# A change to a kernel

A Trainium2 kernel in raw Bass. Each change is traced through the code before it is run; then its result is given, and at the end why.

## The inputs

From the reference program:

~~~python
kernel_name = 'mk_gps_d1_gnn_r8_7035f7'
~~~

The reference program's inputs, by name, type and shape:

~~~text
x: float32 [6250, 256]
src: int32 [100000]
dst: int32 [100000]
edge_type_8: int32 [100000]
L0_gnn_bases: float32 [2, 30, 256, 256]
L0_gnn_coeffs: float32 [2, 8, 30]
L0_gnn_self_loops: float32 [2, 256, 256]
L0_mix_wq: float32 [256, 256]
L0_mix_bq: float32 [256]
L0_mix_wk: float32 [256, 256]
L0_mix_bk: float32 [256]
L0_mix_wv: float32 [256, 256]
L0_mix_bv: float32 [256]
L0_mix_wo: float32 [256, 256]
L0_mix_bo: float32 [256]
L0_ffn_router_w: float32 [32, 256]
L0_ffn_router_b: float32 [32]
L0_ffn_W1: float32 [32, 256, 64]
L0_ffn_b1: float32 [32, 64]
L0_ffn_W2: float32 [32, 64, 256]
L0_ffn_b2: float32 [32, 256]
~~~

## The kernel

This version passes the check below. Parts that the changes do not touch are left out, as marked.

~~~python
from contextlib import ExitStack
import numpy as np
import concourse.bass as bass
from concourse import mybir
F32 = mybir.dt.float32
F32R = mybir.dt.float32r
BF16 = mybir.dt.bfloat16
I32 = mybir.dt.int32
ALU = mybir.AluOpType
ACT = mybir.ActivationFunctionType
AX = mybir.AxisListType
ds = bass.ds
P = 128
N, D = 6250, 256
NB = -(-N // P)
NP = NB * P
LAST = N - (NB - 1) * P
H2 = D // P
NE = 100000
NT = -(-NE // P)
R = 8
NBASE = 30
RW = R + 1
TPG = 4
NG = -(-NT // TPG)
NTP = NG * TPG
RG = 8
ROW = D + 4
SKIP = 1 << 20
XS, XG = 16, 4
WARM = 44
HD = 32
E, HID = 32, 64
MAXT = (NP + E * (P - 1)) // P
EPS = 1e-5
PAD_DST = 8 * N
assert MAXT % XS == 0
def take(eng, sem, n=1):
    eng.wait_ge(sem, n)
    eng.sem_inc(sem, -n)
class Scope:
    def __init__(self, nc, ctx, tag):
        self.nc, self.ctx, self.tag = nc, ctx, tag
    def sb(self, name, shape, dt=F32):
        return self.ctx.enter_context(self.nc.sbuf_tensor(f"{self.tag}_{name}", shape, dt))
    def ps(self, name, shape, dt=F32):
        return self.ctx.enter_context(self.nc.psum_tensor(f"{self.tag}_{name}", shape, dt))
    def sem(self, name):
        return self.nc.alloc_semaphore(f"{self.tag}_{name}")
def blocks_in_twos(eng, step):
    step(0, 0, False)
    with eng.Fori(0, NB // 2) as i:
        step(i * 2 + 1, 1, True)
        step(i * 2 + 2, 0, True)
class Shared:
    def __init__(self, nc, ctx):
        s = Scope(nc, ctx, "g")
        self.xT = s.sb("xT", [P, H2, NP])
        self.dst = s.sb("dst", [P, NTP + TPG])
        self.idx = s.sb("idx", [P, NTP], I32)
        self.bound = s.sb("bound", [1, P], I32)
        self.reuse = s.sb("reuse", [1, NG - RG], I32)
        self.iota = s.sb("iota", [P, P])
        self.ident = s.sb("ident", [P, P])
        self.zero = s.sb("zero", [P, P], BF16)
        self.blockno = s.sb("blockno", [P, NB + 1])
        self.dinv = s.sb("dinv", [P, NB])
        self.e_in, self.bi_out, self.bound_in, self.scattered = (s.sem(n) for n in ("e_in", "bi_out", "bound_in", "scattered"))
        self.landed = [[s.sem(f"landed{l}_{j}") for j in range(RG)] for l in range(2)]
        self.landed_back = [s.sem(f"landed_back{j}") for j in range(RG)]
        self.dve_own = s.sem("dve_own")
        self.xT_ps, self.xT_ok = s.sem("xT_ps"), s.sem("xT_ok")
        self.moved = [s.sem(f"moved{k}") for k in range(2)]
        self.agg_sems = {n: s.sem(n) for n in ("slot_ok", "groups_in", "gate", "ring_ok", "agg_ok", "agg_free",
                                               *(f"oh_ok{t}" for t in range(TPG)), *(f"oh_free{t}" for t in range(TPG)))}
        dram = lambda name, shape, dt: nc.dram_tensor(name, shape, dt).ap()
        self.table = [dram(f"table{l}", (NP * RW, D), F32) for l in range(2)]
        self.wrel = dram("wrel", (2 * R, D * D), F32)
        self.bounds = dram("bounds", (P,), I32)
        self.base = dram("base", (NP, D), F32)
        self.bucket = dram("bucket", (MAXT * P, ROW), F32)
def prepare(nc, g, a):
    G = 7
    NL = NB // G
    IC = 8
    NS = D // 4 // IC
    HALVES = [slice(0, IC * D // 2), slice(IC * D // 2, IC * D)]
    with ExitStack() as ctx:
# ... lines 89 to 95 left out
        srci = s.sb("srci", [P, NTP], I32)
        dl = s.sb("dl", [P, NTP], I32)
        before = s.sb("before", [P, NG - 1])
        b128i = s.sb("b128i", [P, 1], I32)
        b128 = s.sb("b128", [P, 1])
        bf = s.sb("bf", [P, 1])
        bi = s.sb("bi", [P, 1], I32)
        iti = s.sb("iti", [P, P], I32)
        bni = s.sb("bni", [P, NB + 1], I32)
        uio = s.sb("uio", [1, NG - RG], I32)
        ush = s.sb("ush", [1, NG - RG], I32)
        idi = s.sb("idi", [P, P], I32)
        cf = s.sb("cf", [4 * NBASE, 2, 4 * R])
        bs = s.sb("bs", [4 * NBASE, 2, IC * D])
        wst = s.sb("wst", [4 * R, 2, IC * D])
        pT = s.ps("pT", [P, G, H2 * P])
        pw = s.ps("pw", [4 * R, IC * D])
        x_in, x_pad, io, const_ok = (s.sem(n) for n in ("x_in", "x_pad", "io", "const_ok"))
        e_in, bi_out, bound_in = g.e_in, g.bi_out, g.bound_in
        dve_own = g.dve_own
# ... lines 116 to 135 left out
        def _(eng):
            eng.dma_start(xs[:, 0:G, :],
                          a["x"][0:G * P, :].rearrange("(b p) d -> p b d", p=P)).then_inc(x_in, 16)
            eng.dma_start(xs[:, G:NB - 1, :],
                          a["x"][G * P:(NB - 1) * P, :].rearrange("(b p) d -> p b d", p=P)).then_inc(x_in, 16)
            eng.wait_ge(x_pad, 1)
            eng.dma_start(xs[0:LAST, NB - 1, :], a["x"][(NB - 1) * P:N, :]).then_inc(x_in, 16)
            eng.wait_ge(cf_zero, 1)
            for l in range(2):
                for q in range(4):
                    eng.dma_start(cf[q * NBASE:(q + 1) * NBASE, l, q * R:(q + 1) * R],
                                  a["L0_gnn_coeffs"][l]).then_inc(cf_in, 16)
            def load(l, c, k):
                take(eng, bs_free)
                for q in range(4):
                    eng.dma_start(bs[q * NBASE:(q + 1) * NBASE, k, :],
                                  bases[l][q, :, ds(c * (IC * D), IC * D)]).then_inc(bs_in[k], 16)
            steps(eng, load, lambda c: None)
        @block.gpsimd
        def _(eng):
            eng.memset(xs[:, NB - 1, :], 0.0).then_inc(x_pad, 1)
            eng.memset(cf[:, :, :], 0.0).then_inc(cf_zero, 1)
            eng.iota(iti[:, :], [[1, P]], base=0, channel_multiplier=0).then_inc(io, 1)
            eng.iota(bni[:, :], [[P, NB + 1]], base=0, channel_multiplier=0).then_inc(io, 1)
            eng.iota(b128i[:, :], [[1, 1]], base=0, channel_multiplier=P).then_inc(io, 1)
            eng.iota(uio[:, :], [[1, NG - RG]], base=1, channel_multiplier=0).then_inc(io, 1)
            eng.iota(idi[:, :], [[-1, P]], base=0, channel_multiplier=1).then_inc(io, 1)
            eng.dma_start(dsti[:, :], a["dst"]).then_inc(e_in, 16)
            eng.dma_start(eti[:, :], a["edge_type_8"]).then_inc(e_in, 16)
            eng.dma_start(srci[:, :], a["src"]).then_inc(e_in, 16)
            eng.dma_start(dl[:, :], a["dst"][P - 1:P, :].to_broadcast([P, NTP])).then_inc(e_in, 16)
            eng.wait_ge(bi_ok, 1)
            eng.dma_start(g.bounds.rearrange("(p c) -> p c", c=1), bi[:, :]).then_inc(bi_out, 16)
            eng.wait_ge(bi_out, 16)
            eng.dma_start(g.bound[:, :], g.bounds.rearrange("(a w) -> a w", a=1)).then_inc(bound_in, 16)
            eng.wait_ge(bound_in, 16)
        @block.vector
        def _(eng):
            def seq(ins):
                ins.then_inc(dve_own, 1)
                take(eng, dve_own)
            eng.sem_inc(xT_psfree, 1)
            eng.sem_inc(xn_free, 1)
            eng.wait_ge(io, 5)
            nc.vector.memset(g.zero[:, :], 0.0)
            nc.vector.tensor_copy(g.iota[:, :], iti[:, :])
            nc.vector.tensor_copy(g.blockno[:, :], bni[:, :])
            seq(nc.vector.tensor_copy(b128[:, :], b128i[:, :]))
            nc.vector.tensor_scalar(g.ident[:, :], idi[:, :], 0.0, None, ALU.is_equal).then_inc(const_ok, 1)
            def norm(c):
                xg = xs[:, ds(c * G, G), :]
                spread = lambda k: st[:, k, :].unsqueeze(2).to_broadcast([P, G, D])
                seq(nc.vector.tensor_reduce(st[:, 0, :], xg, AX.X, ALU.add))
# ... lines 189 to 191 left out
                seq(nc.vector.tensor_reduce(st[:, 0, :], sq[:, :, :], AX.X, ALU.add))
                nc.vector.tensor_scalar(st[:, 2, :], st[:, 0, :], 1.0 / D, EPS, ALU.mult, ALU.add).then_inc(var_ok, 1)
                take(eng, std_ok)
                seq(nc.vector.reciprocal(st[:, 1, :], st[:, 3, :]))
# ... lines 196 to 199 left out
            steps(eng, lambda l, c, k: None, norm)
            eng.wait_ge(e_in, 64)
            nc.vector.tensor_copy(g.dst[:, 0:NTP], dsti[:, :])
            nc.vector.scalar_tensor_tensor(out=g.idx[:, :], in0=srci[:, :], scalar=float(RW), in1=eti[:, :],
                                           op0=ALU.mult, op1=ALU.add)
            last = dl[:, TPG - 1:(NG - 1) * TPG:TPG]
            seq(nc.vector.tensor_scalar(before[:, :], last, b128[:, 0:1], None, ALU.is_lt))
            seq(nc.vector.tensor_reduce(bf[:, :], before[:, :], AX.X, ALU.add))
            nc.vector.tensor_copy(bi[:, :], bf[:, :]).then_inc(bi_ok, 1)
            seq(nc.vector.tensor_scalar(ush[:, :], dl[0:1, TPG - 1:(NG - RG) * TPG:TPG], 7, None, ALU.logical_shift_right))
            seq(nc.vector.tensor_tensor(g.reuse[:, :], ush[:, :], uio[:, :], ALU.add))
        @block.tensor
        def _(eng):
            def weights(l, c, k):
                take(eng, bs_in[k], 64)
                for half in HALVES:
                    take(eng, w_psfree)
                    for n in range(half.start, half.stop, 512):
                        mm = nc.tensor.matmul(pw[:, n:n + 512], cf[:, l, :], bs[:, k, n:n + 512], start=True, stop=True)
                    mm.then_inc(w_ps, 1)
            def norm(c):
                take(eng, xn_ok)
                take(eng, xT_psfree)
                for j in range(G):
                    for h in range(H2):
                        mm = nc.tensor.transpose(pT[:, j, h * P:(h + 1) * P], xn[:, j, h * P:(h + 1) * P], g.ident[:, :])
                mm.then_inc(xT_ps, 1)
            eng.wait_ge(const_ok, 1)
            eng.wait_ge(cf_in, 128)
            steps(eng, weights, norm)
        @block.scalar
        def _(eng):
            def weights(l, c, k):
                take(eng, w_out[k], 64)
                for half in HALVES:
                    take(eng, w_ps)
                    nc.scalar.copy(wst[:, k, half], pw[:, half]).then_inc(w_sb, 1)
                    if half is HALVES[1]:
                        eng.sem_inc(bs_free, 1)
                    take(eng, w_sb)
                    eng.sem_inc(w_psfree, 1)
                for q in range(4):
                    eng.dma_start(g.wrel[l * R:(l + 1) * R, ds(c * (IC * D) + q * (D * D // 4), IC * D)],
                                  wst[q * R:(q + 1) * R, k, :]).then_inc(w_out[k], 16)
            def norm(c):
# ... lines 245 to 248 left out
                for j in range(G):
                    ins = nc.scalar.copy(g.xT[:, :, ds(c * (G * P) + j * P, P)],
                                         pT[:, j, :].rearrange("p (h n) -> p h n", h=H2))
                ins.then_inc(xT_psfree, 1)
            eng.sem_inc(w_psfree, 2)
            eng.sem_inc(bs_free, 2)
# ... lines 255 to 259 left out
def attention(nc, g, a):
    with ExitStack() as ctx:
# ... lines 262 to 286 left out
        with ExitStack() as c1:
# ... lines 288 to 292 left out
            def _(eng):
                eng.dma_start(wkv[:, :, 0:D], mat("L0_mix_wk")).then_inc(load, 16)
                eng.dma_start(wkv[:, :, D:2 * D], mat("L0_mix_wv")).then_inc(load, 16)
                eng.dma_start(bkv[:, 0:D], row("L0_mix_bk")).then_inc(load, 16)
                eng.dma_start(bkv[:, D:2 * D], row("L0_mix_bv")).then_inc(load, 16)
                eng.dma_start(wq[:, :, :], mat("L0_mix_wq")).then_inc(load, 16)
                eng.dma_start(wo[:, :, :], mat("L0_mix_wo")).then_inc(load, 16)
                eng.dma_start(bo[:, :], row("L0_mix_bo")).then_inc(load, 16)
                eng.dma_start(bq[:, :], a["L0_mix_bq"]).then_inc(load, 16)
                eng.wait_ge(zrow_ok, 2)
                eng.dma_start(g.bucket.rearrange("(t p) d -> p t d", p=P),
                              zrow[:, :].unsqueeze(1).to_broadcast([P, MAXT, ROW])).then_inc(zeroed, 16)
                eng.wait_ge(zeroed, 16)
                eng.wait_ge(load, 128)
            @block.gpsimd
            def _(eng):
                nc.gpsimd.memset(zrow[:, :], 0.0).then_inc(zrow_ok, 1)
                eng.wait_ge(zrow_ok, 1)
                nc.gpsimd.memset(zrow[:, D:D + 1].bitcast(I32), SKIP).then_inc(zrow_ok, 1)
                def copy(b, k):
                    take(eng, cut_free)
                    nc.gpsimd.tensor_copy(cut[:, k, :, :], g.xT[:, :, ds(b * P, P)]).then_inc(cut_ok, 1)
                eng.sem_inc(cut_free, 2)
                with eng.Fori(0, NB // 2) as i:
                    copy(i * 2, 0)
                    copy(i * 2 + 1, 1)
                copy(NB - 1, 0)
            @block.tensor
            def _(eng):
                def project(b, k):
                    take(eng, p_free)
                    take(eng, cut_ok)
                    for h in range(H2):
                        mm = nc.tensor.matmul(pk[:, k, :], cut[:, k, h, :], wkv[:, h, :],
                                              start=(h == 0), stop=(h == H2 - 1))
                    mm.then_inc(p_ok, 1)
                def outer(k, first=False, last=False):
                    rows = LAST if last else P
                    take(eng, kf_ok)
                    for h in range(H2):
                        mm = nc.tensor.matmul(pkv[:, h, 0:P + 2], kf[0:rows, k, h * P:(h + 1) * P], vb[0:rows, k, h, :],
                                              start=first, stop=last, skip_group_check=True)
                    mm.then_inc(kv_done if last else kf_free, 1)
                eng.wait_ge(load, 128)
                project(0, 0)
                project(1, 1)
                project(2, 0)
                outer(0, first=True)
                with eng.Fori(0, (NB - 3) // 2) as i:
                    for u in range(2):
                        project(i * 2 + 3 + u, 1 - u)
                        outer(1 - u)
                outer(1)
                outer(0, last=True)
            @block.vector
            def _(eng):
                def seq(ins):
                    ins.then_inc(dve_own, 1)
                    take(eng, dve_own)
                def front(k):
                    take(eng, p_ok)
                    eng.sem_inc(cut_free, 1)
                    take(eng, kf_free)
                    nc.vector.tensor_tensor(kt[:, k, :], pk[:, k, 0:D], bkv[:, 0:D], ALU.add).then_inc(kt_ok, 1)
                    nc.vector.tensor_tensor(vb[:, k, :, 0:P], pk[:, k, D:2 * D].rearrange("p (h n) -> p h n", h=H2),
                                            bkv[:, D:2 * D].rearrange("p (h n) -> p h n", h=H2), ALU.add).then_inc(p_free, 1)
# ... lines 359 to 381 left out
            def _(eng):
                def block_k(k):
                    take(eng, kt_ok)
                    nc.scalar.activation(ke[:, k, :], kt[:, k, :], ACT.Exp)
                    nc.scalar.activation(kr[:, k, :], kt[:, k, :], ACT.Relu).then_inc(er_ok, 1)
                with eng.Fori(0, NB // 2):
                    block_k(0)
                    block_k(1)
                block_k(0)
        with ExitStack() as c2:
            queries_and_messages(nc, g, a, c2, wq, wo, bq, bo, kvd, ksd)
CHUNKS = [(n, min(n + 512, RW * D)) for n in range(0, RW * D, 512)]
# ... lines 394 to 401 left out
    def __init__(self, nc, s, g, l):
        self.nc, self.g, self.l = nc, g, l
        self.wr = s.sb("wr", [P, H2, RW, D])
        self.rows = s.sb("rows", [P, 2, RW * D])
        self.pm = s.ps("pm", [P, len(CHUNKS), 512])
        self.chunk_ok, self.chunk_free, self.rows_ok = s.sem("chunk_ok"), s.sem("chunk_free"), s.sem("rows_ok")
        self.stored = [s.sem(f"stored{k}") for k in range(2)]
    def multiply(self, eng, xT, first=0, end=len(CHUNKS)):
# ... lines 410 to 417 left out
    def multiply_split(self, eng, x, w, first=0, end=len(CHUNKS)):
# ... lines 419 to 435 left out
    def begin(self, eng):
        eng.sem_inc(self.chunk_free, len(CHUNKS))
        for k in range(2):
            eng.sem_inc(self.stored[k], 16)
    def end(self, eng):
        for k in range(2):
            eng.wait_ge(self.stored[k], 16)
# ... lines 443 to 449 left out
def queries_and_messages(nc, g, a, ctx, wq, wo, bq, bo, kvd, ksd):
# ... lines 451 to 476 left out
    def _(eng):
        load_weights(eng, g, a, m.wr, 0, load)
        def load_x(b, k, rows=P):
            take(eng, xb_free)
            eng.dma_start(xb[0:rows, k, :], a["x"][ds(b * P, rows), :]).then_inc(xb_in[k], 16)
        def store(b, k):
            take(eng, ob_ok)
            eng.dma_start(g.base[ds(b * P, P), :], ob[:, k, :]).then_inc(ob_out[k], 16)
        eng.sem_inc(xb_free, 2)
        load_x(0, 0)
        load_x(1, 1)
        with eng.Fori(0, NB // 2 - 1) as i:
            for k in range(2):
                store(i * 2 + k, k)
                load_x(i * 2 + 2 + k, k)
        store(NB - 3, 0)
        load_x(NB - 1, 0, LAST)
        store(NB - 2, 1)
        store(NB - 1, 0)
        for k in range(2):
            eng.wait_ge(ob_out[k], 16)
    @block.gpsimd
    def _(eng):
        def step(b, k, prev):
            take(eng, cut_free)
            nc.gpsimd.tensor_copy(cut[:, k, :, :], g.xT[:, :, ds(b * P, P)]).then_inc(cut_ok, 1)
        eng.sem_inc(cut_free, 2)
        blocks_in_twos(eng, step)
    @block.tensor
    def _(eng):
        def project():
            take(eng, oT_ok)
            take(eng, o_free)
            for h in range(H2):
                mm = nc.tensor.matmul(po[:, 0:D], oT[:, h, :], wo[:, h, :], start=(h == 0), stop=(h == H2 - 1))
            mm.then_inc(o_ok, 1)
        def step(b, k, prev):
            take(eng, cut_ok)
            take(eng, q_free)
            for n in range(H2):
                for h in range(H2):
                    mm = nc.tensor.matmul(pq[:, n, :], wq[:, h, n * P:(n + 1) * P], cut[:, k, h, :],
                                          start=(h == 0), stop=(h == H2 - 1))
            mm.then_inc(q_ok, 1)
            take(eng, low_ok)
            x, w = (high[:, k, :, :], low[:, k, :, :]), (whigh, wlow)
            m.multiply_split(eng, x, w, 0, 2)
            if prev:
                project()
            m.multiply_split(eng, x, w, 2)
            take(eng, qf_ok)
            for n in range(H2):
                nc.tensor.matmul(pnd[:, 0, n, :], kvd[:, n, :], qf[:, n, :], start=True, stop=True)
                mm = nc.tensor.matmul(pnd[:, 1, n, :], ksd[:, n, :], qf[:, n, :], start=True, stop=True)
            mm.then_inc(nd_ok, 1)
        take(eng, low_ok)
        blocks_in_twos(eng, step)
        project()
    @block.scalar
    def _(eng):
        def high_part(b, k):
            nc.scalar.copy(high[:, k, :, :], g.xT[:, :, ds(b * P, P)]).then_inc(high_ok, 1)
        def step(b, k, prev, last):
            take(eng, q_ok)
            for n in range(H2):
                ins = nc.scalar.activation(qe[:, n, :], pq[:, n, :], ACT.Exp, bias=bq[:, n:n + 1])
            ins.then_inc(qe_ok, 1)
            if not last:
                high_part(b + 1, 1 - k)
            m.store(eng, b, k)
            eng.sem_inc(cut_free, 1)
        m.begin(eng)
        eng.wait_ge(load, 48)
        nc.scalar.copy(whigh[:, :, :], m.wr[:, :, :, :].rearrange("p h r o -> p h (r o)")).then_inc(high_ok, 1)
        high_part(0, 0)
        blocks_ahead(eng, step)
        m.end(eng)
    @block.vector
    def _(eng):
        def seq(ins):
            ins.then_inc(dve_own, 1)
            take(eng, dve_own)
        def finish(k):
            take(eng, xb_in[k], 16)
            take(eng, ob_out[k], 16)
            seq(nc.vector.tensor_tensor(ob[:, k, :], xb[:, k, :], bo[:, :], ALU.add))
            eng.sem_inc(xb_free, 1)
            take(eng, o_ok)
            seq(nc.vector.tensor_tensor(ob[:, k, :], ob[:, k, :], po[:, 0:D], ALU.add))
            eng.sem_inc(o_free, 1)
            eng.sem_inc(ob_ok, 1)
        def low_part(b, k):
            take(eng, high_ok)
            nc.vector.tensor_tensor(low[:, k, :, :], g.xT[:, :, ds(b * P, P)], high[:, k, :, :],
                                    ALU.subtract).then_inc(low_ok, 1)
        def step(b, k, prev, last):
            take(eng, qe_ok)
            for n in range(H2):
                ins = nc.vector.tensor_scalar(qr[:, n, :], pq[:, n, :], bq[:, n:n + 1], 0.0, ALU.add, ALU.max)
            seq(ins)
            eng.sem_inc(q_free, 1)
            seq(nc.vector.scalar_tensor_tensor(out=qf[:, :, :], in0=qe[:, :, :], scalar=1.0, in1=qr[:, :, :],
                                               op0=ALU.min, op1=ALU.add))
            eng.sem_inc(qf_ok, 1)
            if not last:
                low_part(b + 1, 1 - k)
            if prev:
                finish(1 - k)
            take(eng, nd_ok)
            seq(nc.vector.tensor_scalar(den[:, :, :], pnd[:, 1, :, :], 1e-6, None, ALU.add))
            seq(nc.vector.reciprocal(den[:, :, :], den[:, :, :]))
            seq(nc.vector.tensor_tensor(oT[:, :, :], pnd[:, 0, :, :], den[:, :, :], ALU.mult))
            eng.sem_inc(oT_ok, 1)
        eng.sem_inc(q_free, 1)
        eng.sem_inc(o_free, 1)
        for k in range(2):
            eng.sem_inc(ob_out[k], 16)
        take(eng, high_ok)
        nc.vector.tensor_tensor(wlow[:, :, :], m.wr[:, :, :, :].rearrange("p h r o -> p h (r o)"), whigh[:, :, :],
                                ALU.subtract).then_inc(low_ok, 1)
        low_part(0, 0)
        blocks_ahead(eng, step)
        finish((NB - 1) % 2)
class Aggregate:
    def __init__(self, nc, s, g, l):
        self.nc, self.g, self.l = nc, g, l
        self.ring = s.sb("ring", [P, RG, TPG, ROW])
        self.slot = s.sb("slot", [P, 2 * RG * TPG], I32)
        self.col = s.sb("col", [P, 2, P])
        self.oh = s.sb("oh", [P, TPG, P])
        self.pagg = s.ps("pagg", [P, 2, 512])
        sems = g.agg_sems
        self.pairs = s.sem("pairs")
        self.slot_ok, self.groups_in, self.gate, self.ring_ok = (sems[n] for n in ("slot_ok", "groups_in", "gate", "ring_ok"))
        self.landed = g.landed[l]
        self.agg_ok, self.agg_free = sems["agg_ok"], sems["agg_free"]
        self.oh_ok = [sems[f"oh_ok{t}"] for t in range(TPG)]
        self.oh_free = [sems[f"oh_free{t}"] for t in range(TPG)]
    def groups_of(self, eng, b):
        return (eng.value_load(self.g.bound[0:1, ds(b, 1)], min_val=0, max_val=NG - 1),
                eng.value_load(self.g.bound[0:1, ds(b + 1, 1)], min_val=0, max_val=NG - 1))
    def count(self, eng):
        def one(i, j):
            eng.wait_ge(self.landed[j], i * (16 * TPG) + 16 * TPG)
            eng.sem_inc(self.groups_in, 1)
        with eng.Fori(0, NG // RG) as i:
            for j in range(RG):
                one(i, j)
        for j in range(NG % RG):
            one(NG // RG, j)
    def gather(self, eng):
        def groups(i, half, wait=True, n=RG):
            to = half * RG * TPG
            self.nc.gpsimd.tensor_copy(self.slot[:, to:to + n * TPG],
                                       self.g.idx[:, ds(i * (RG * TPG), n * TPG)]).then_inc(self.slot_ok, 1)
            take(eng, self.slot_ok)
            for j in range(n):
                if wait:
                    last = eng.value_load(self.g.reuse[0:1, ds(i * RG + j - RG, 1)], min_val=1, max_val=NG + NB)
                    eng.wait_ge(self.pairs, last)
                    eng.sem_inc(self.gate, 1)
                for t in range(TPG):
                    at = to + j * TPG + t
                    eng.indirect_dma_start(self.ring[:, j, t, 0:D], None, self.g.table[self.l][:, :],
                                           bass.IndirectOffsetOnAxis(ap=self.slot[:, at:at + 1], axis=0)
                                           ).then_inc(self.landed[j], 16)
        full = NG // RG
        groups(0, 0, wait=False)
        with eng.Fori(0, (full - 1) // 2) as i:
            groups(i * 2 + 1, 1)
            groups(i * 2 + 2, 0)
        for i in range(1 + (full - 1) // 2 * 2, full):
            groups(i, i % 2)
        if NG % RG:
            groups(full, full % 2, n=NG % RG)
    def begin(self, eng):
        eng.sem_inc(self.agg_free, 2)
        for t in range(TPG):
            eng.sem_inc(self.oh_free[t], 1)
        for j in range(RG):
            ins = self.nc.vector.memset(self.ring[:, j, :, D:ROW], 1.0)
        ins.then_inc(self.ring_ok, 1)
    def end(self, eng):
        take(eng, self.agg_free, 2)
        for t in range(TPG):
            take(eng, self.oh_ok[t])
    def numbers(self, b, k, seq):
        g = self.g
        seq(self.nc.vector.tensor_scalar(self.col[:, k, :], g.iota[:, :], g.blockno[:, ds(b, 1)], None, ALU.add))
    def pair(self, eng, q, k):
        for t in range(TPG):
            take(eng, self.oh_free[t])
            self.nc.vector.tensor_scalar(self.oh[:, t, :].unsqueeze(1), self.col[:, ds(k, 1), :],
                                         self.g.dst[:, ds(q * TPG + t, 1)], None, ALU.is_equal).then_inc(self.oh_ok[t], 1)
    def first_pair(self, eng, seq):
        self.numbers(0, 0, seq)
        self.pair(eng, 0, 0)
    def onehots(self, eng, b, k, seq):
        q0, q1 = self.groups_of(eng, b)
        self.numbers(b + 1, 1 - k, seq)
        with eng.Fori(q0, q1 + 1) as q:
            more = ((q1 - q + 255) >> 8) & 1
            self.pair(eng, q + more, more * (2 * k - 1) + (1 - k))
    def sum(self, eng, b, k):
        nc, g, pagg = self.nc, self.g, self.pagg
        q0, q1 = self.groups_of(eng, b)
        take(eng, self.agg_free)
        nc.tensor.matmul(pagg[:, k, 0:2], g.zero[:, :], g.zero[:, 0:2], start=True, stop=False, skip_group_check=True)
        with eng.Fori(q0, q1 + 1) as q:
            eng.wait_ge(self.groups_in, q + 1)
            for t in range(TPG):
                take(eng, self.oh_ok[t])
                nc.tensor.matmul(pagg[:, k, 0:D + 1], self.oh[:, t, :],
                                 self.ring[:, ds(q & (RG - 1), 1), t, 0:D + 1].rearrange("p o n -> p (o n)"),
                                 start=False, stop=False, skip_group_check=True).then_inc(self.oh_free[t], 1)
            nc.tensor.matmul(pagg[:, k, 0:2], g.zero[:, :], g.zero[:, 0:2], start=False, stop=False,
                             skip_group_check=True).then_inc(self.pairs, 1)
        nc.tensor.matmul(pagg[:, k, 0:2], g.zero[:, :], g.zero[:, 0:2], start=False, stop=True,
                         skip_group_check=True).then_inc(self.agg_ok, 1)
def gnn_first(nc, g, a):
    with ExitStack() as ctx:
        s = Scope(nc, ctx, "gnn0")
        m = Messages(nc, s, g, 1)
        agg = Aggregate(nc, s, g, 0)
        own = s.sb("own", [P, 2, D])
        xn = s.sb("xn", [P, D])
# ... lines 703 to 709 left out
        def _(eng):
            load_weights(eng, g, a, m.wr, 1, load)
            agg.count(eng)
        @block.gpsimd
        def _(eng):
            agg.gather(eng)
        @block.vector
        def _(eng):
            def seq(ins):
                ins.then_inc(dve_own, 1)
                take(eng, dve_own)
            def step(b, k, prev):
                agg.onehots(eng, b, k, seq)
                take(eng, agg.agg_ok)
                seq(nc.vector.tensor_scalar(dm[:, :], agg.pagg[:, k, D:D + 1], 1.0, None, ALU.max))
                seq(nc.vector.reciprocal(g.dinv[:, ds(b, 1)], dm[:, :]))
                take(eng, xn_free)
                take(eng, own_in[k], 16)
                seq(nc.vector.scalar_tensor_tensor(out=xn[:, :], in0=agg.pagg[:, k, 0:D], scalar=g.dinv[:, ds(b, 1)],
                                                   in1=own[:, k, :], op0=ALU.mult, op1=ALU.add))
                eng.sem_inc(agg.agg_free, 1)
                seq(nc.vector.tensor_scalar(xn[:, :], xn[:, :], 0.0, None, ALU.max))
                eng.sem_inc(xn_ok, 1)
            eng.sem_inc(xn_free, 1)
            agg.begin(eng)
            agg.first_pair(eng, seq)
            blocks_in_twos(eng, step)
            agg.end(eng)
        @block.tensor
        def _(eng):
            def step(b, k, prev):
                agg.sum(eng, b, k)
                if prev:
                    take(eng, xT_ok)
                    m.multiply(eng, xT)
                take(eng, xn_ok)
                for h in range(H2):
                    mm = nc.tensor.transpose(pT[:, h * P:(h + 1) * P], xn[:, h * P:(h + 1) * P], g.ident[:, :])
                mm.then_inc(xT_ps, 1)
            take(eng, agg.ring_ok)
            eng.wait_ge(load, 48)
            blocks_in_twos(eng, step)
            take(eng, xT_ok)
            m.multiply(eng, xT)
            eng.sem_inc(agg.groups_in, -NG)
        @block.scalar
        def _(eng):
            def step(b, k, prev):
                rows = g.table[0][ds(b * (P * RW), P * RW), :].rearrange("(p r) d -> p r d", r=RW)
                eng.dma_start(own[:, k, :], rows[:, R, :]).then_inc(own_in[k], 16)
                if prev:
                    m.store(eng, b - 1, 1 - k)
                take(eng, xT_ps)
                eng.sem_inc(xn_free, 1)
                nc.scalar.copy(xT[:, :, :], pT[:, 0:D].rearrange("p (h n) -> p h n", h=H2)).then_inc(xT_ok, 1)
            m.begin(eng)
            blocks_in_twos(eng, step)
            m.store(eng, NB - 1, (NB - 1) % 2)
            m.end(eng)
def gnn_second(nc, g, a, r):
    with ExitStack() as ctx:
        s = Scope(nc, ctx, "gnn1")
        agg = Aggregate(nc, s, g, 1)
        own = s.sb("own", [P, 2, D])
        base = s.sb("base", [P, 2, D])
# ... lines 775 to 790 left out
        def _(eng):
            eng.dma_start(rw[:, :, :], a["L0_ffn_router_w"].rearrange("(h p) e -> p h e", p=P)).then_inc(load, 16)
            agg.count(eng)
        @block.gpsimd
        def _(eng):
            eng.iota(nodei[:, :], [[P, NB]], base=0, channel_multiplier=1).then_inc(node_ok, 1)
            agg.gather(eng)
        @block.vector
        def _(eng):
            def seq(ins):
                ins.then_inc(dve_own, 1)
                take(eng, dve_own)
            def finish(b, k):
                x2 = r.x2[:, ds(b, 1), 0:D].rearrange("p o d -> p (o d)")
                take(eng, agg.agg_ok)
                take(eng, own_in[k], 16)
                seq(nc.vector.scalar_tensor_tensor(out=sm[:, :], in0=agg.pagg[:, k, 0:D], scalar=g.dinv[:, ds(b, 1)],
                                                   in1=own[:, k, :], op0=ALU.mult, op1=ALU.add))
                eng.sem_inc(agg.agg_free, 1)
                take(eng, base_in[k], 16)
                seq(nc.vector.tensor_tensor(x2, sm[:, :], base[:, k, :], ALU.add))
                seq(nc.vector.bn_stats(st[:, 0:6], x2))
                nc.vector.bn_aggr(st[:, 6:8], st[:, 0:6]).then_inc(var_ok, 1)
                take(eng, std_ok)
                seq(nc.vector.reciprocal(st[:, 7:8], st[:, 8:9]))
                take(eng, xf_free)
                seq(nc.vector.tensor_scalar(xf[:, k, :], x2, st[:, 6:7], st[:, 7:8], ALU.subtract, ALU.mult))
                eng.sem_inc(xf_ok, 1)
                nc.vector.tensor_copy(r.x2[:, ds(b, 1), D + 1:D + 3], st[:, 6:8].unsqueeze(1))
            def step(b, k, prev):
                agg.onehots(eng, b, k, seq)
                finish(b, k)
            eng.sem_inc(xf_free, 2)
            nc.vector.memset(r.x2[:, :, D + 3:ROW], 0.0)
            eng.wait_ge(node_ok, 1)
            nc.vector.tensor_copy(r.x2[:, :, D:D + 1].bitcast(I32), nodei[:, :].unsqueeze(2))
            agg.begin(eng)
            seq(nc.vector.memset(eps[:, :], EPS))
            agg.first_pair(eng, seq)
            blocks_in_twos(eng, step)
            agg.end(eng)
        @block.tensor
        def _(eng):
            def logits(k):
                take(eng, xf_ok)
                for h in range(H2):
                    mm = nc.tensor.transpose(pT[:, h * P:(h + 1) * P], xf[:, k, h * P:(h + 1) * P], g.ident[:, :])
                mm.then_inc(xT_ps, 1)
                take(eng, xfT_ok)
                eng.sem_inc(xf_free, 1)
                take(eng, lg_free)
                for h in range(H2):
                    mm = nc.tensor.matmul(pl[:, 0:E], xfT[:, h, :], rw[:, h, :], start=(h == 0), stop=(h == H2 - 1))
                mm.then_inc(lg_ok, 1)
            def step(b, k, prev):
                agg.sum(eng, b, k)
                if prev:
                    logits(1 - k)
            take(eng, agg.ring_ok)
            eng.wait_ge(load, 16)
            blocks_in_twos(eng, step)
            logits((NB - 1) % 2)
            eng.sem_inc(agg.groups_in, -NG)
        @block.scalar
        def _(eng):
            def logits(b):
                take(eng, xT_ps)
                nc.scalar.copy(xfT[:, :, :], pT[:, 0:D].rearrange("p (h n) -> p h n", h=H2)).then_inc(xfT_ok, 1)
                take(eng, lg_ok)
                nc.scalar.copy(r.lg[:, ds(b * E, E)], pl[:, 0:E]).then_inc(lg_free, 1)
            def step(b, k, prev):
                rows = g.table[1][ds(b * (P * RW), P * RW), :].rearrange("(p r) d -> p r d", r=RW)
                eng.dma_start(own[:, k, :], rows[:, R, :]).then_inc(own_in[k], 16)
                eng.dma_start(base[:, k, :], g.base[ds(b * P, P), :]).then_inc(base_in[k], 16)
                if prev:
                    logits(b - 1)
                take(eng, var_ok)
                nc.scalar.activation(st[:, 8:9], st[:, 7:8], ACT.Sqrt, bias=eps[:, :]).then_inc(std_ok, 1)
            eng.sem_inc(lg_free, 1)
            blocks_in_twos(eng, step)
            logits(NB - 1)
class Routed:
    def __init__(self, s):
        self.x2 = s.sb("x2", [P, NB, ROW])
        self.lg = s.sb("lg", [P, NB * E])
def experts(nc, g, a, r, out):
    with ExitStack() as ctx:
# ... lines 878 to 883 left out
        oh = s.sb("oh", [P, NB * E], BF16)
# ... lines 885 to 887 left out
        one = s.sb("one", [P, P], BF16)
# ... lines 889 to 903 left out
        pT, ph, py = psum[:, 0:2, :], psum[0:HID, 2:4, :], psum[:, 4:6, :]
        acc = run[:, 0, :]
        one_ok, rb_in, oh_ok, cnt_ps, rank_ps, pos_ok, tiles_ok, ones_ok = (s.sem(n) for n in (
            "one_ok", "rb_in", "oh_ok", "cnt_ps", "rank_ps", "pos_ok", "tiles_ok", "ones_ok"))
# ... lines 908 to 913 left out
        landed = [s.sem(f"landed{k}") for k in range(XS)]
# ... lines 915 to 921 left out
        def _(eng):
            eng.dma_start(rb[:, :], a["L0_ffn_router_b"].rearrange("(o d) -> o d", o=1).to_broadcast([P, E])).then_inc(rb_in, 16)
            eng.dma_start(w1[:, :, :], a["ffn_first"]).then_inc(w_in, 16)
            eng.dma_start(w2[:, :, :], a["ffn_second"]).then_inc(w_in, 16)
            eng.wait_ge(scattered, 16 * NB)
            for c in range(MAXT // XG):
                lo = c * XG % XS
                for u in range(lo, lo + XG):
                    if c * XG >= XS:
                        eng.wait_ge(landed[u], 16 * (c * XG // XS))
                eng.dma_start(xb[:, lo:lo + XG, :], g.bucket[c * XG * P:(c + 1) * XG * P, :].rearrange("(t p) d -> p t d", p=P)
                              ).then_inc(x_in[c % (XS // XG)], 16)
            for k in range(XS):
                eng.wait_ge(landed[k], 16 * (MAXT // XS))
        @block.gpsimd
        def _(eng):
            nc.gpsimd.memset(one[:, :], 1.0).then_inc(one_ok, 1)
            eng.wait_ge(one_ok, 1)
            nc.gpsimd.affine_select(out=tri[:, :], in_=one[:, :], compare_op=ALU.is_gt, fill=0.0, base=0,
                                    pattern=[[1, P]], channel_multiplier=-1).then_inc(one_ok, 1)
            eng.wait_ge(pos_ok, 1)
            for b in range(NB):
                eng.indirect_dma_start(g.bucket[:, :], bass.IndirectOffsetOnAxis(ap=posi[:, b:b + 1], axis=0),
                                       r.x2[:, b, :], None).then_inc(scattered, 16)
                if b == NB - 5:
                    eng.sem_inc(nearly, 1)
            for t in range(MAXT):
                eng.wait_ge(y_ok, t + 1)
                eng.indirect_dma_start(out[:, :], bass.IndirectOffsetOnAxis(ap=xb[:, t % XS, D:D + 1].bitcast(I32), axis=0),
                                       xb[:, t % XS, 0:D], None, bounds_check=N - 1, oob_is_err=False
                                       ).then_inc(landed[t % XS], 16)
        @block.tensor
        def _(eng):
            def turn(t):
                for h in range(H2):
                    mm = nc.tensor.transpose(pT[:, t % 2, h * P:(h + 1) * P], xf[:, t % 8, h * P:(h + 1) * P], g.ident[:, :])
                mm.then_inc(xT_ps, 1)
            def hidden(t):
                for h in range(H2):
                    mm = nc.tensor.matmul(ph[:, t % 2, 0:P], ws[:, t % 4, h * HID:(h + 1) * HID], xT[:, t % 2, h, :],
                                          start=(h == 0), stop=(h == H2 - 1))
                mm.then_inc(h_ps, 1)
            def result(t):
                nc.tensor.matmul(py[:, t % 2, 0:D], hT[:, t % 2, :],
                                 w2[:, ds(of[t // XG][t % XG], 1), :].rearrange("p o d -> p (o d)"),
                                 start=True, stop=True).then_inc(y_ps, 1)
            eng.wait_ge(one_ok, 2)
            eng.wait_ge(oh_ok, 1)
            nc.tensor.matmul(pc[:, 4, 0:E], one[:, :], acc[:, NB * E:(NB + 1) * E], start=True, stop=True).then_inc(cnt_ps, 1)
            for n, (lo, hi) in enumerate(cuts):
                nc.tensor.matmul(pr[:, n, 0:hi - lo], tri[:, :], oh[:, lo:hi], start=True, stop=False)
                mm = nc.tensor.matmul(pr[:, n, 0:hi - lo], one[:, :], acc[:, lo:hi], start=False, stop=True)
            mm.then_inc(rank_ps, 1)
            eng.wait_ge(bank_ok, 1)
            eng.wait_ge(tiles_ok, 1)
# ... lines 977 to 998 left out
        def _(eng):
            V = nc.vector
            def seq(ins):
                ins.then_inc(dve_own, 1)
                take(eng, dve_own)
            def norm(t):
# ... lines 1005 to 1011 left out
            def result(t):
                eng.wait_ge(y_ps, t + 1)
                x = xb[:, t % XS, 0:D]
                V.scalar_tensor_tensor(out=x, in0=py[:, t % 2, 0:D], scalar=0.0, in1=x, op0=ALU.max, op1=ALU.add).then_inc(y_ok, 1)
            row = g.iota[:, 0:E]
            V.memset(hT[HID:HID + 1, :, :], 1.0).then_inc(ones_ok, 1)
# ... lines 1018 to 1059 left out
            seq(V.tensor_reduce(te[:, :], tl[:, :, :], AX.X, ALU.add))
            V.tensor_scalar(tei[:, :], te[:, :], float(E - 1), None, ALU.min).then_inc(tiles_ok, 1)
            for t in range(6):
                norm(t)
# ... lines 1064 to 1092 left out
def program(nc, a, out):
    with ExitStack() as ctx:
        g = Shared(nc, ctx)
        had = nc.snapshot_sems()
        prepare(nc, g, a)
        nc.clear_and_free_semaphores(nc.allocated_since(had))
        nc.all_engine_barrier()
        attention(nc, g, a)
        gnn_first(nc, g, a)
        r = Routed(Scope(nc, ctx, "rt"))
        gnn_second(nc, g, a, r)
        experts(nc, g, a, r, out)
def by_partition(edges, fill):
    padded = np.full((NTP * P,), fill, edges.dtype)
    padded[:NE] = edges
    return np.ascontiguousarray(padded.reshape(NTP, P).T)
def kernel(**inputs):
    import concourse.bacc as bacc
    from concourse.bass_utils import run_bass_kernel_spmd
    layout = dict(inputs)
    layout["src"] = by_partition(np.asarray(inputs["src"]), 0)
# ... lines 1114 to 1126 left out
    for name, value in layout.items():
        value = np.ascontiguousarray(value)
        arrays[f"in_{name}"] = value
        a[name] = nc.dram_tensor(f"in_{name}", value.shape, mybir.dt.from_np(value.dtype), kind="ExternalInput").ap()
    out = nc.dram_tensor("out", (N, D), F32, kind="ExternalOutput").ap()
# ... lines 1132 to 1135 left out
~~~

## The check

Each version is built for the chip and then run in the instruction-level simulator with its race detector on. The run must end, and the outputs must be finite and agree with the reference within bounds. A version can fail by a data race, a semaphore race, a deadlock, NaN or inf, wrong values, a read of memory that it has not written, or a refusal by the build. The simulator fills memory that was never written with NaN and refuses most reads of bytes that still belong to an earlier tile. The race detector takes semaphore waits and drains, with what follows from them, as order. Queue order serves between TensorE's matmuls and transposes, except in the row-tile case below; on another engine it does not order a compute instruction's write after an earlier compute instruction's read, whatever the distance. It also counts as data races, when nothing orders them, two engines on one PSUM bank and 32-partition quadrant, reads included; two matmuls from different row tiles of one tiling mode into one bank and quadrant; and two Pool instructions in which different Q7 cores both read or both write the same 16 partitions, the cores being counted from each operand's start partition. A wait on an engine's compute instruction covers its earlier compute instructions. Most reads of SBUF or PSUM bytes last written under another tensor's name are refused, padding included.

## Change 1, to the kernel above

~~~diff
--- before.py
+++ after.py
@@ -25,10 +25,11 @@
 NG = -(-NT // TPG)
 NTP = NG * TPG
 RG = 8
+HALF = 2
 ROW = D + 4
 SKIP = 1 << 20
 XS, XG = 16, 4
-WARM = 44
+WARM = 116
 HD = 32
 E, HID = 32, 64
 MAXT = (NP + E * (P - 1)) // P
@@ -59,7 +60,6 @@
         self.dst = s.sb("dst", [P, NTP + TPG])
         self.idx = s.sb("idx", [P, NTP], I32)
         self.bound = s.sb("bound", [1, P], I32)
-        self.reuse = s.sb("reuse", [1, NG - RG], I32)
         self.iota = s.sb("iota", [P, P])
         self.ident = s.sb("ident", [P, P])
         self.zero = s.sb("zero", [P, P], BF16)
@@ -71,8 +71,8 @@
         self.dve_own = s.sem("dve_own")
         self.xT_ps, self.xT_ok = s.sem("xT_ps"), s.sem("xT_ok")
         self.moved = [s.sem(f"moved{k}") for k in range(2)]
-        self.agg_sems = {n: s.sem(n) for n in ("slot_ok", "groups_in", "gate", "ring_ok", "agg_ok", "agg_free",
-                                               *(f"oh_ok{t}" for t in range(TPG)), *(f"oh_free{t}" for t in range(TPG)))}
+        self.agg_sems = {n: s.sem(n) for n in ("groups_in", "ring_ok", "agg_ok", "agg_free",
+                                               *(f"oh_ok{h}" for h in range(HALF)), *(f"oh_free{h}" for h in range(HALF)))}
         dram = lambda name, shape, dt: nc.dram_tensor(name, shape, dt).ap()
         self.table = [dram(f"table{l}", (NP * RW, D), F32) for l in range(2)]
         self.wrel = dram("wrel", (2 * R, D * D), F32)
@@ -102,8 +102,6 @@
         bi = s.sb("bi", [P, 1], I32)
         iti = s.sb("iti", [P, P], I32)
         bni = s.sb("bni", [P, NB + 1], I32)
-        uio = s.sb("uio", [1, NG - RG], I32)
-        ush = s.sb("ush", [1, NG - RG], I32)
         idi = s.sb("idi", [P, P], I32)
         cf = s.sb("cf", [4 * NBASE, 2, 4 * R])
         bs = s.sb("bs", [4 * NBASE, 2, IC * D])
@@ -158,7 +156,6 @@
             eng.iota(iti[:, :], [[1, P]], base=0, channel_multiplier=0).then_inc(io, 1)
             eng.iota(bni[:, :], [[P, NB + 1]], base=0, channel_multiplier=0).then_inc(io, 1)
             eng.iota(b128i[:, :], [[1, 1]], base=0, channel_multiplier=P).then_inc(io, 1)
-            eng.iota(uio[:, :], [[1, NG - RG]], base=1, channel_multiplier=0).then_inc(io, 1)
             eng.iota(idi[:, :], [[-1, P]], base=0, channel_multiplier=1).then_inc(io, 1)
             eng.dma_start(dsti[:, :], a["dst"]).then_inc(e_in, 16)
             eng.dma_start(eti[:, :], a["edge_type_8"]).then_inc(e_in, 16)
@@ -176,7 +173,7 @@
                 take(eng, dve_own)
             eng.sem_inc(xT_psfree, 1)
             eng.sem_inc(xn_free, 1)
-            eng.wait_ge(io, 5)
+            eng.wait_ge(io, 4)
             nc.vector.memset(g.zero[:, :], 0.0)
             nc.vector.tensor_copy(g.iota[:, :], iti[:, :])
             nc.vector.tensor_copy(g.blockno[:, :], bni[:, :])
@@ -206,8 +203,6 @@
             seq(nc.vector.tensor_scalar(before[:, :], last, b128[:, 0:1], None, ALU.is_lt))
             seq(nc.vector.tensor_reduce(bf[:, :], before[:, :], AX.X, ALU.add))
             nc.vector.tensor_copy(bi[:, :], bf[:, :]).then_inc(bi_ok, 1)
-            seq(nc.vector.tensor_scalar(ush[:, :], dl[0:1, TPG - 1:(NG - RG) * TPG:TPG], 7, None, ALU.logical_shift_right))
-            seq(nc.vector.tensor_tensor(g.reuse[:, :], ush[:, :], uio[:, :], ALU.add))
         @block.tensor
         def _(eng):
             def weights(l, c, k):
@@ -600,97 +595,76 @@
 class Aggregate:
     def __init__(self, nc, s, g, l):
         self.nc, self.g, self.l = nc, g, l
+        self.width = D + 1 if l == 0 else D
         self.ring = s.sb("ring", [P, RG, TPG, ROW])
-        self.slot = s.sb("slot", [P, 2 * RG * TPG], I32)
-        self.col = s.sb("col", [P, 2, P])
-        self.oh = s.sb("oh", [P, TPG, P])
+        self.col = s.sb("col", [P, P])
+        self.oh = s.sb("oh", [P, HALF, TPG // HALF, P])
         self.pagg = s.ps("pagg", [P, 2, 512])
         sems = g.agg_sems
-        self.pairs = s.sem("pairs")
-        self.slot_ok, self.groups_in, self.gate, self.ring_ok = (sems[n] for n in ("slot_ok", "groups_in", "gate", "ring_ok"))
+        self.freed = s.sem("freed")
+        self.groups_in, self.ring_ok = sems["groups_in"], sems["ring_ok"]
         self.landed = g.landed[l]
         self.agg_ok, self.agg_free = sems["agg_ok"], sems["agg_free"]
-        self.oh_ok = [sems[f"oh_ok{t}"] for t in range(TPG)]
-        self.oh_free = [sems[f"oh_free{t}"] for t in range(TPG)]
+        self.oh_ok = [sems[f"oh_ok{h}"] for h in range(HALF)]
+        self.oh_free = [sems[f"oh_free{h}"] for h in range(HALF)]
     def groups_of(self, eng, b):
         return (eng.value_load(self.g.bound[0:1, ds(b, 1)], min_val=0, max_val=NG - 1),
                 eng.value_load(self.g.bound[0:1, ds(b + 1, 1)], min_val=0, max_val=NG - 1))
     def count(self, eng):
-        def one(i, j):
-            eng.wait_ge(self.landed[j], i * (16 * TPG) + 16 * TPG)
+        for q in range(NG):
+            eng.wait_ge(self.landed[q % RG], 16 * sum(min(TPG, NT - p * TPG) for p in range(q % RG, q + 1, RG)))
             eng.sem_inc(self.groups_in, 1)
-        with eng.Fori(0, NG // RG) as i:
-            for j in range(RG):
-                one(i, j)
-        for j in range(NG % RG):
-            one(NG // RG, j)
     def gather(self, eng):
-        def groups(i, half, wait=True, n=RG):
-            to = half * RG * TPG
-            self.nc.gpsimd.tensor_copy(self.slot[:, to:to + n * TPG],
-                                       self.g.idx[:, ds(i * (RG * TPG), n * TPG)]).then_inc(self.slot_ok, 1)
-            take(eng, self.slot_ok)
-            for j in range(n):
-                if wait:
-                    last = eng.value_load(self.g.reuse[0:1, ds(i * RG + j - RG, 1)], min_val=1, max_val=NG + NB)
-                    eng.wait_ge(self.pairs, last)
-                    eng.sem_inc(self.gate, 1)
-                for t in range(TPG):
-                    at = to + j * TPG + t
-                    eng.indirect_dma_start(self.ring[:, j, t, 0:D], None, self.g.table[self.l][:, :],
-                                           bass.IndirectOffsetOnAxis(ap=self.slot[:, at:at + 1], axis=0)
-                                           ).then_inc(self.landed[j], 16)
-        full = NG // RG
-        groups(0, 0, wait=False)
-        with eng.Fori(0, (full - 1) // 2) as i:
-            groups(i * 2 + 1, 1)
-            groups(i * 2 + 2, 0)
-        for i in range(1 + (full - 1) // 2 * 2, full):
-            groups(i, i % 2)
-        if NG % RG:
-            groups(full, full % 2, n=NG % RG)
+        for q in range(NG):
+            if q >= RG:
+                eng.wait_ge(self.freed, q - RG + 2)
+            for t in range(min(TPG, NT - q * TPG)):
+                at = q * TPG + t
+                eng.indirect_dma_start(self.ring[:, q % RG, t, 0:D], None, self.g.table[self.l][:, :],
+                                       bass.IndirectOffsetOnAxis(ap=self.g.idx[:, at:at + 1], axis=0)
+                                       ).then_inc(self.landed[q % RG], 16)
     def begin(self, eng):
         eng.sem_inc(self.agg_free, 2)
-        for t in range(TPG):
-            eng.sem_inc(self.oh_free[t], 1)
-        for j in range(RG):
-            ins = self.nc.vector.memset(self.ring[:, j, :, D:ROW], 1.0)
-        ins.then_inc(self.ring_ok, 1)
+        eng.sem_inc(self.freed, 1)
+        for h in range(HALF):
+            eng.sem_inc(self.oh_free[h], 1)
+        if self.l == 0:
+            for j in range(RG):
+                ins = self.nc.vector.memset(self.ring[:, j, :, D:ROW], 1.0)
+            ins.then_inc(self.ring_ok, 1)
     def end(self, eng):
         take(eng, self.agg_free, 2)
-        for t in range(TPG):
-            take(eng, self.oh_ok[t])
-    def numbers(self, b, k, seq):
-        g = self.g
-        seq(self.nc.vector.tensor_scalar(self.col[:, k, :], g.iota[:, :], g.blockno[:, ds(b, 1)], None, ALU.add))
-    def pair(self, eng, q, k):
-        for t in range(TPG):
-            take(eng, self.oh_free[t])
-            self.nc.vector.tensor_scalar(self.oh[:, t, :].unsqueeze(1), self.col[:, ds(k, 1), :],
-                                         self.g.dst[:, ds(q * TPG + t, 1)], None, ALU.is_equal).then_inc(self.oh_ok[t], 1)
-    def first_pair(self, eng, seq):
-        self.numbers(0, 0, seq)
-        self.pair(eng, 0, 0)
-    def onehots(self, eng, b, k, seq):
+        for h in range(HALF):
+            take(eng, self.oh_free[h])
+    def onehots(self, eng, b, seq):
+        n = TPG // HALF
         q0, q1 = self.groups_of(eng, b)
-        self.numbers(b + 1, 1 - k, seq)
+        seq(self.nc.vector.tensor_scalar(self.col[:, :], self.g.iota[:, :], self.g.blockno[:, ds(b, 1)], None, ALU.add))
         with eng.Fori(q0, q1 + 1) as q:
-            more = ((q1 - q + 255) >> 8) & 1
-            self.pair(eng, q + more, more * (2 * k - 1) + (1 - k))
+            for h in range(HALF):
+                take(eng, self.oh_free[h])
+                self.nc.vector.tensor_tensor(self.oh[:, h, :, :], self.col[:, :].unsqueeze(1).to_broadcast([P, n, P]),
+                                             self.g.dst[:, ds(q * TPG + h * n, n)].unsqueeze(2).to_broadcast([P, n, P]),
+                                             ALU.is_equal).then_inc(self.oh_ok[h], 1)
     def sum(self, eng, b, k):
-        nc, g, pagg = self.nc, self.g, self.pagg
+        nc, g, pagg, n = self.nc, self.g, self.pagg, TPG // HALF
         q0, q1 = self.groups_of(eng, b)
         take(eng, self.agg_free)
+        eng.sem_inc(self.freed, -1)
         nc.tensor.matmul(pagg[:, k, 0:2], g.zero[:, :], g.zero[:, 0:2], start=True, stop=False, skip_group_check=True)
         with eng.Fori(q0, q1 + 1) as q:
             eng.wait_ge(self.groups_in, q + 1)
-            for t in range(TPG):
-                take(eng, self.oh_ok[t])
-                nc.tensor.matmul(pagg[:, k, 0:D + 1], self.oh[:, t, :],
-                                 self.ring[:, ds(q & (RG - 1), 1), t, 0:D + 1].rearrange("p o n -> p (o n)"),
-                                 start=False, stop=False, skip_group_check=True).then_inc(self.oh_free[t], 1)
-            nc.tensor.matmul(pagg[:, k, 0:2], g.zero[:, :], g.zero[:, 0:2], start=False, stop=False,
-                             skip_group_check=True).then_inc(self.pairs, 1)
+            for h in range(HALF):
+                take(eng, self.oh_ok[h])
+                for i in range(n):
+                    t = h * n + i
+                    mm = nc.tensor.matmul(pagg[:, k, 0:self.width], self.oh[:, h, i, :],
+                                          self.ring[:, ds(q & (RG - 1), 1), t, 0:self.width].rearrange("p o n -> p (o n)"),
+                                          start=False, stop=False, skip_group_check=True)
+                    if t == 0:
+                        mm.then_inc(self.freed, 1)
+                    elif i == n - 1:
+                        mm.then_inc(self.oh_free[h], 1)
         nc.tensor.matmul(pagg[:, k, 0:2], g.zero[:, :], g.zero[:, 0:2], start=False, stop=True,
                          skip_group_check=True).then_inc(self.agg_ok, 1)
 def gnn_first(nc, g, a):
@@ -719,7 +693,7 @@
                 ins.then_inc(dve_own, 1)
                 take(eng, dve_own)
             def step(b, k, prev):
-                agg.onehots(eng, b, k, seq)
+                agg.onehots(eng, b, seq)
                 take(eng, agg.agg_ok)
                 seq(nc.vector.tensor_scalar(dm[:, :], agg.pagg[:, k, D:D + 1], 1.0, None, ALU.max))
                 seq(nc.vector.reciprocal(g.dinv[:, ds(b, 1)], dm[:, :]))
@@ -732,7 +706,6 @@
                 eng.sem_inc(xn_ok, 1)
             eng.sem_inc(xn_free, 1)
             agg.begin(eng)
-            agg.first_pair(eng, seq)
             blocks_in_twos(eng, step)
             agg.end(eng)
         @block.tensor
@@ -818,7 +791,7 @@
                 eng.sem_inc(xf_ok, 1)
                 nc.vector.tensor_copy(r.x2[:, ds(b, 1), D + 1:D + 3], st[:, 6:8].unsqueeze(1))
             def step(b, k, prev):
-                agg.onehots(eng, b, k, seq)
+                agg.onehots(eng, b, seq)
                 finish(b, k)
             eng.sem_inc(xf_free, 2)
             nc.vector.memset(r.x2[:, :, D + 3:ROW], 0.0)
@@ -826,7 +799,6 @@
             nc.vector.tensor_copy(r.x2[:, :, D:D + 1].bitcast(I32), nodei[:, :].unsqueeze(2))
             agg.begin(eng)
             seq(nc.vector.memset(eps[:, :], EPS))
-            agg.first_pair(eng, seq)
             blocks_in_twos(eng, step)
             agg.end(eng)
         @block.tensor
@@ -846,7 +818,6 @@
                 agg.sum(eng, b, k)
                 if prev:
                     logits(1 - k)
-            take(eng, agg.ring_ok)
             eng.wait_ge(load, 16)
             blocks_in_twos(eng, step)
             logits((NB - 1) % 2)
~~~

### Trace

1. Hunks in order.
 - Constants: `HALF = 2`; `WARM` goes 44 to 116.
 - `g.reuse` goes. Semaphores `slot_ok` and `gate` go, and `oh_ok` and `oh_free` become two each.
 - `prepare`: `uio`, `ush`, their iota and two vector instructions go; the wait becomes `io, 4`.
 - `Aggregate.__init__`: `slot` goes, `col` becomes [P, P], `oh` becomes [P, 2, 2, P], `pairs` is replaced by `freed`, and `width` is 257 or 256.
 - `count` and `gather` are unrolled; the last group gathers only its real tiles; offsets come from `g.idx`.
 - `begin` and `end` alter the initial tokens, and the ring memset is for layer 0 only.
 - `onehots` uses `tensor_tensor` on two tiles at a time and loses its prefetch.
 - `sum` decrements `freed` per block and increments it at t == 0.
 - `gnn_first` and `gnn_second` drop `first_pair`; the second also drops `take(eng, agg.ring_ok)`.

2. Constants. NT = 782, NG = 196, NTP = 784. The users of `WARM` are in left-out lines, so nothing is claimed about it.

3. `io`. The remaining iotas are iti, bni, b128i and idi: four increments, so `wait_ge(io, 4)` covers them all. No printed line still names `reuse`, `uio`, `slot_ok` or `gate`.

4. `count`. For q = 0 the wait is 64; for q = 8 it is 128. For q = 195 (slot 3) the 25 terms are 24 × 64 plus 2 × 16 = 1568. `gather` issues exactly 2 DMAs for q = 195 (`NT - 780 = 2`), so 1568 is reached. Could two groups of one slot be in flight together and fill each other's count? Group q + 8 waits for `freed` ≥ q + 2, which follows a matmul of group q + 1, which waits for `groups_in` ≥ q + 2, which follows the full landing of q. No overlap exists.

5. Last group. Tiles t = 2, 3 of slot 3 are not gathered for q = 195. The matmul there reads the bytes of group 187, landed earlier under the same name and finite. The weights come from columns 782 and 783 of `g.dst`, written by `tensor_copy(g.dst[:, 0:NTP], ...)`. Their host fill is in left-out lines of `kernel`; `PAD_DST` = 50000 is above any block number, which gives zero one-hots. The product is zero.

6. `g.idx` as offset. `prepare` writes it on Vector, and `nc.all_engine_barrier()` follows. The column slice [P, 1] has the same form as the old slot slice. Later code only reads it.

7. `onehots`. Inputs are `col` broadcast over tiles, [P, 2, 128], and `dst` broadcast over columns, [P, 2, 128]; the output is [P, 2, 128] fp32. Both inputs start at partition 0, so the Trainium skill's different-quadrant hang on VectorE does not arise. `col` is now single: does writing it for block b + 1 race with block b's reads? Each read carries `then_inc(self.oh_ok[h], 1)`, TensorE takes it before its matmuls, the closing matmul raises `agg_ok`, and Vector takes `agg_ok` in the same step before the next `onehots`. The write after the read is ordered by that chain.

8. `oh` tokens. Each `oh_free[h]` starts at 1, Vector takes one per pair, and the i == 1 matmul (t = 1 or t = 3) returns it after both reads. Index t = 0 increments only `freed`, and t = 2 increments nothing. After the last pair one token remains, and `end` takes it, so layer 1 starts from 0. `oh_ok` balances within every pair.

9. Ring columns. In layer 1 the matmul reads 0:256, all written by the gather; column 256 is neither set nor read. In layer 0 the memset covers D:ROW and `ring_ok` is taken. The first zero matmul clears the bank's bits, as the Trainium skill's PSUM page describes for a first matmul, so the 256-wide sum starts by overwriting.

10. `freed` values. Vector adds 1 in `begin`. TensorE does `eng.sem_inc(self.freed, -1)` per block, then +1 for each pair. Blocks share a boundary group, since q0 of block b + 1 equals q1 of block b.
 - Suppose bounds 0, 4, 8. Block 0: 1, then 0, then 1, 2, 3, 4, 5 after groups 0 to 4.
 - Block 1: 5 − 1 = 4, then group 4 again gives 5, then 6, 7, 8, 9.
 - So after the first matmul of group q the value is q + 1, and it peaks there before the drop.
 - Pool's wait for group 8 is `freed` ≥ 2, meaning group 1 has begun, so group 0 is finished and will not be read again. Group 195 waits for 189. Every wait is reachable and none is early, so ring reuse is correct and there is no deadlock.

11. Semaphore order on `freed`. Does every wait have one set of increments that meets it? Pool waits with `eng.wait_ge(self.freed, q - RG + 2)`, but the decrement is TensorE's, not the waiter's. Take q = 11: the wait is for 5. Block 0's matmul of group 4 raises the count to 5; block 1's −1 takes it to 4; block 1's repeat of group 4 raises it to 5 again. The wait can be met by either increment, depending on when Pool arrives.
 - Does anything order the −1 with Pool's wait? Before it TensorE has only `take(eng, self.agg_free)`, a token from Vector. Nothing from Pool returns to TensorE saying that its wait has passed; `groups_in` for a later group is waited for only afterwards. With 8 slots of lead, Pool may be before or after that wait.
 - All the printed `take` pairs differ here: the waiting engine itself subtracts, which orders its own wait. The replaced `pairs` only rose. Here a decrement from another engine is unordered with a wait, and different increments can meet that wait.

12. Start of layer 1. Vector does `sem_inc(self.agg_free, 2)` before `sem_inc(self.freed, 1)`. In `gnn_first`, `ring_ok` comes after both and TensorE takes it first. In `gnn_second` that take is gone, so TensorE may pass `agg_free` and subtract from `freed` before Vector has added. Nothing orders the +1 with the −1: a second loose end on the same semaphore.

13. Weighing. Data order, values, counts and tokens close in steps 4 to 10. The remaining fault is the falling `freed`, met first in `gnn_first` when the second block's decrement is unordered with Pool's waits; step 12 adds a later one. The data would still come out right, so the doubt is whether the detector accepts a conservative decrement. By the wording of the check, a semaphore race is the forecast.

Verdict before the run: it fails with a semaphore race (chance of passing: 36 in 100).

### Result

The version failed with a semaphore race.

~~~text
SemaphoreRace: Pool (I-2289) waits for semaphore $182 gnn0_freed >= 4 but is not ordered after PE (I-5076) (decremented it to 3), which can make it false again after PE (I-5004) (incremented it to 4) met it: on hardware the wait may pass before that, after it, or never.
~~~

## Trying a fix

Step 11 found it: I-5004 lifts `gnn0_freed` to 4, I-5076, the per-block `eng.sem_inc(self.freed, -1)`, returns it to 3, and Pool's `>= 4`, group 10's wait, is unordered with that. A count that only rises repairs this; it also closes step 12.

~~~diff
--- before.py
+++ after.py
@@ -618,5 +618,5 @@
         for q in range(NG):
             if q >= RG:
-                eng.wait_ge(self.freed, q - RG + 2)
+                eng.wait_ge(self.freed, q - RG + 1)
             for t in range(min(TPG, NT - q * TPG)):
                 at = q * TPG + t
@@ -626,5 +626,4 @@
     def begin(self, eng):
         eng.sem_inc(self.agg_free, 2)
-        eng.sem_inc(self.freed, 1)
         for h in range(HALF):
             eng.sem_inc(self.oh_free[h], 1)
@@ -651,7 +650,6 @@
         q0, q1 = self.groups_of(eng, b)
         take(eng, self.agg_free)
-        eng.sem_inc(self.freed, -1)
         nc.tensor.matmul(pagg[:, k, 0:2], g.zero[:, :], g.zero[:, 0:2], start=True, stop=False, skip_group_check=True)
-        with eng.Fori(q0, q1 + 1) as q:
+        def group(q, fresh):
             eng.wait_ge(self.groups_in, q + 1)
             for h in range(HALF):
@@ -662,8 +660,11 @@
                                           self.ring[:, ds(q & (RG - 1), 1), t, 0:self.width].rearrange("p o n -> p (o n)"),
                                           start=False, stop=False, skip_group_check=True)
-                    if t == 0:
+                    if t == 0 and fresh:
                         mm.then_inc(self.freed, 1)
                     elif i == n - 1:
                         mm.then_inc(self.oh_free[h], 1)
+        group(q0, False)
+        with eng.Fori(q0 + 1, q1 + 1) as q:
+            group(q, True)
         nc.tensor.matmul(pagg[:, k, 0:2], g.zero[:, :], g.zero[:, 0:2], start=False, stop=True,
                          skip_group_check=True).then_inc(self.agg_ok, 1)
~~~

The first group of each block, group 0 or a repeat, no longer counts, so the first matmul of group q brings `freed` to q. Pool's wait, lowered by one, still means that group q - RG is finished, and nothing subtracts. The new risk is a block with q0 equal to q1, which needs a loop of no passes; the average is about four groups per block. Indexing the ring by q0 outside a loop is a smaller risk. Chance of passing: 77 in 100.

The patched version passed the check.

The pass confirms that a rising `freed` with waits of `q - RG + 1` satisfies the detector in both layers; the patched version was not run on a chip. It cures the fault: no subtraction is left, no order is added, and the constant thresholds stay. It gives up the single loop over a block's groups.

## Why change 1 failed

The rule that decides it, as the message applies it: a wait that an increment has met must not be left unordered with a later decrement that can make it false again. A `take` is safe because its own engine subtracts after the wait. Before the change `pairs` only rose, and `g.reuse` carried the repeated boundary groups in the threshold.

On a chip (not run) the code points to no harm from the reported pair. Either increment that meets the wait shows the older group finished, and a missed count returns when the next block repeats its landed boundary group, so "or never" does not fit this pair.

The trace in hindsight. The forecast of the trace was right, and step 11 decided it. Its sample, q = 11 waiting for 5, assumed a block boundary at group 4; the reported pair is one group earlier. The recounts hold: 1568 for slot 3, 189 for group 195, value q + 1 after the first matmul of group q. The result settles the closing doubt: the detector does not accept this decrement, however conservative its values, while it is unordered with the wait. Step 12's second fault, the unordered +1 and −1 at the start of layer 1, was not reached; the patched version has neither operation. Step 5 leaned on the left-out host fill of `dst`.

To carry over. When a counter is made to fall so that its thresholds become simple constants, check which engine subtracts: a decrement by an engine other than the waiter needs an order with every wait it can make false again, even if the values never let a wait pass too early.
